# A change to a kernel

A Trainium2 kernel in raw Bass. Each change is traced through the code before it is run; then its result is given, and at the end why.

## The kernel

This version passes the check below. Parts that the changes do not touch are left out, as marked.

~~~python
from contextlib import ExitStack
import concourse.bass as bass
from concourse import mybir
ALU = mybir.AluOpType
ACT = mybir.ActivationFunctionType
F32 = mybir.dt.float32
U8 = mybir.dt.uint8
U32 = mybir.dt.uint32
AX_X = mybir.AxisListType.X
P = 128
D = 128
Q = 32
A = P // Q
IB = 512
TPB = IB // P
SB = 2 * IB
SPC = 8
LN_EPS = 1e-5
SLOPE = 0.2
F_CAP = 75.0
LEAST = 1e-37
LOWEST = -3.0e38
def resnorm_two_graph_layers(nc, x, adj, item, w_item, b_item, w_user, b_user, w_att, a_att, out):
    N = x.shape[0]
    NB = N // IB
    TAIL = N - NB * IB
    TG = -(-TAIL // Q)
    TW = TG * Q
    STEPS = -(-N // P)
    WIN = STEPS * Q
    BASE = [0, WIN, 2 * WIN, N - WIN]
    DUP = 3 * WIN - BASE[3]
    NC = -(-STEPS // SPC)
    LS = STEPS - (NC - 1) * SPC
    NP = NB * IB + IB
    HC = NC // 2
    RAW = 5
    HG = IB // Q // 2
    PW = 2 * SPC * Q
    UPB = NC
    HALVES = 2 * NC
    NK = (NB + 1) // 2
    KW = IB + TAIL
    TZ = D + 2
    OD = D + 1
    SG = 4
    SGROUPS = -(-STEPS // SG)
    S1 = 64
    ITEM_GROUPS = [(0,)] + [(c, c + 1) for c in range(1, NC - 1, 2)] + [(NC - 1,)]
    WB = IB // 4
    assert NC % 2 == 0 and NB % 2 == 1 and UPB % RAW == 0 and 0 < DUP < P and TG > HG and NK == NC
    assert TAIL == 2 * P + 16 and S1 % SG == 0 and BASE[3] + S1 * Q <= NB * IB
    def steps_of(c):
        return SPC if c < NC - 1 else LS
    with ExitStack() as ctx:
        def sb(name, shape, dt=F32):
            return ctx.enter_context(nc.sbuf_tensor(name, shape, dt))
        def sem(name):
            return ctx.enter_context(nc.semaphore(name))
        mask_dram = nc.dram_tensor("mask_scratch", [NB + 1, P, NC * WB], U32, kind="Internal").ap()
        x1_dram = nc.dram_tensor("x1_scratch", [NP, D], F32, kind="Internal").ap()
        t_dram = nc.dram_tensor("t_scratch", [1, NP], F32, kind="Internal").ap()
        s_dram = nc.dram_tensor("s_scratch", [1, NP], F32, kind="Internal").ap()
# ... lines 64 to 67 left out
        sums, quot, relu_p, exp_n, x1_in = (area_h[:, 2 * uw + i * SB:2 * uw + (i + 1) * SB] for i in range(5))
# ... lines 69 to 93 left out
        ident = z_right[:, 0:P]
        ones = sb("ones", [P, P])
        drop_last = sb("drop_last", [P, P])
        w_in = sb("w_in", [P, 3, D])
# ... lines 98 to 102 left out
        b_user_col = sb("b_user_col", [P, 1])
        eps_col = sb("eps_col", [P, 1])
        x1_acc = sb("x1_acc", [P, IB])
        x_mean = sb("x_mean", [P, P])
        wh_mean = sb("wh_mean", [P, D])
        ts_col = sb("ts_col", [P, 2, TPB])
        ts_row = sb("ts_row", [2 * TPB, P])
        t_max = sb("t_max", [P, NB + 2])
# ... lines 111 to 115 left out
        a_col = sb("a_col", [P, STEPS])
        ab_col = sb("ab_col", [P, STEPS])
        c_col = sb("c_col", [P, STEPS])
        den = sb("den", [P, 4, 2 * TPB])
        stats = sb("stats", [P, 2 * TPB, 6])
        mv = sb("mv", [P, 2 * TPB, 2])
        std_o = sb("std_o", [P, 2 * TPB])
        rstd_o = sb("rstd_o", [P, 2 * TPB])
        mean_r = sb("mean_r", [P, 2 * TPB])
        banks = [ctx.enter_context(nc.psum_tensor(f"bank{i}", [P, IB], F32)) for i in range(8)]
# ... lines 126 to 130 left out
        acc2 = (banks[0:2], banks[2:4])
        ps_out = banks[4:7]
        ps_top = banks[7]
        ps_last = banks[4:8]
# ... lines 135 to 189 left out
        s_capped = sem("s_capped")
        f_ready = sem("f_ready")
        x1_sum_product = sem("x1_sum_product")
        x1_mean_made = sem("x1_mean_made")
        wh_mean_product = sem("wh_mean_product")
        wh_mean_ready = sem("wh_mean_ready")
        mask_loaded = [sem("mask_loaded0"), sem("mask_loaded1")]
        mask_unpacked = sem("mask_unpacked")
        weights_made = sem("weights_made")
        step_contracted = sem("step_contracted")
        sums_sb = sem("sums_sb")
        out_product = sem("out_product")
        den_sb = sem("den_sb")
        den_steps = sem("den_steps")
        quotients = sem("quotients")
        exp_done = sem("exp_done")
        elu_done = sem("elu_done")
        x1_loaded = sem("x1_loaded")
# ... lines 208 to 212 left out
        rows_ready = sem("rows_ready")
        rows_stored = sem("rows_stored")
        pair_product = sem("pair_product")
        pair_den = sem("pair_den")
        pair_quotient = sem("pair_quotient")
        pair_exp = sem("pair_exp")
        pair_elu = sem("pair_elu")
        pair_residual = sem("pair_residual")
# ... lines 221 to 224 left out
        def blocks(eng, body):
            body(0, 0, IB, True)
            body(1, 1, IB, False)
            body(2, 0, IB, False)
            with eng.Fori(3, NB - 1, 2) as k:
                body(k, 1, IB, False)
                body(k + 1, 0, IB, False)
            body(NB, 1, TW, False)
        def super_blocks(eng, body):
            body(0, 0, SB, True)
            body(1, 1, SB, False)
            with eng.Fori(1, NK // 2 - 1) as half:
                body(2 * half, 0, SB, False)
                body(2 * half + 1, 1, SB, False)
            body(NK - 2, 0, SB, False)
            body(NK - 1, 1, KW, False)
        def is_first(k):
            return isinstance(k, int) and k == 0
        def tiles_of(width):
            return [(t, min(P, width - t * P)) for t in range(-(-width // P))]
        def last_pairs():
            tiles = tiles_of(KW)
            return [(g, tiles[2 * g:2 * g + 2]) for g in range(-(-len(tiles) // 2))]
# ... lines 248 to 312 left out
            def block_loads(k, par, width, first):
                for u in range(UPB):
                    if first and u < RAW:
                        continue
                    if u == 0:
                        load_x(k, width)
                    load_adjacency(sp, k, u, width, (0, 1))
            blocks(sp, block_loads)
            def load_mask(k, par):
                for half in range(2):
                    src = mask_dram[bass.ds(2 * k + half, 1), :, :].rearrange("o p (c w) -> (o p) c w", w=WB)
                    sp.dma_start(packed_in[:, par, :, half * WB:(half + 1) * WB], src).then_inc(mask_loaded[par], 16)
            def load_x1(k):
                if not is_first(k):
                    sp.wait_ge(residual2_added, k)
                sp.dma_start(x1_in.rearrange("p (t d) -> p t d", d=D),
                             x1_dram[bass.ds(k * SB, SB), :].rearrange("(t p) d -> p t d", p=P)).then_inc(x1_loaded, 16)
            def load_t(part):
                lo, hi = (0, S1) if part == 0 else (S1, STEPS)
                for a in range(A):
                    src = t_dram[:, BASE[a] + lo * Q:BASE[a] + hi * Q].rearrange("o (s j) -> (o s) j", j=Q)
                    if part == 0:
                        src = src.rearrange("(b s) j -> s b j", s=Q)
                        dst = t_blocks[a * Q:(a + 1) * Q, 0:S1].rearrange("p (b j) -> p b j", j=Q)
                    else:
                        dst = t_blocks[a * Q:a * Q + hi - lo, S1:S1 + Q]
                    sp.dma_start(dst, src).then_inc(t_loaded[part], 16)
            def load_right(part):
                lo, hi = ((0, S1 // 2), (S1 // 2, S1), (S1, STEPS))[part]
                for a in range(A):
                    rows = x1_dram[BASE[a] + lo * Q:BASE[a] + hi * Q, :]
                    sp.dma_start(awh[a * Q:(a + 1) * Q, lo:hi, :], rows.rearrange("(s j) d -> j s d", j=Q)).then_inc(awh_loaded[part], 16)
# ... lines 345 to 370 left out
            def layer2(k, par, width, first):
                if not (isinstance(k, int) and k >= NK - 1):
                    if not (isinstance(k, int) and k >= NK - 2):
                        sp.wait_ge(mask_unpacked, (k + 1) * NC)
                        load_mask(k + 2, par)
                    load_x1(k + 1)
# ... lines 377 to 413 left out
        def _(pe):
            def item_transposes(c):
                for group, chunks in enumerate(ITEM_GROUPS):
                    if c == chunks[0]:
                        pe.wait_ge(item_loaded[group], 16 * A)
                if c >= 2:
                    pe.wait_ge(item_turned_sb, c - 1)
                order = ident.rearrange("p (a g j) -> p g a j", a=A, j=Q // SPC) if steps_of(c) == SPC else ident
                for s in range(steps_of(c)):
                    to = item_banks[c % 2][s // 4][:, (s % 4) * P:(s % 4 + 1) * P]
                    mm = nc.tensor.transpose(to, h[:, c * SPC + s, :], order)
                mm.then_inc(item_turned, 1)
            def h_products(c):
                n = steps_of(c)
                pe.wait_ge(item_turned_sb, c + 1)
                if c >= 2:
                    pe.wait_ge(h_ready, c - 1)
                for s in range(n):
                    mm = nc.tensor.matmul(h_banks[c % 2][s // 4][:, (s % 4) * D:(s % 4 + 1) * D],
                                          item_t[:, c % 2, s * P:(s + 1) * P], w_t[:, 0, :], start=True, stop=True)
                mm.then_inc(h_product, 1)
# ... lines 435 to 457 left out
            def z_rows(k, width):
                pe.wait_ge(residual_added, k + 1)
                if is_first(k):
                    pe.wait_ge(z_right_made, 1)
                else:
                    pe.wait_ge(x1_rows_ready, k)
                for t, m in tiles_of(width):
                    mm = nc.tensor.matmul(ps_z[t // 2][0:m, (t % 2) * TZ:(t % 2 + 1) * TZ], yz[:, t * P:t * P + m], z_right[:, :],
                                          start=True, stop=True)
                mm.then_inc(z_rows_ready, 1)
            def scores_back(k):
                pe.wait_ge(scores_made, k + 1)
                if not is_first(k):
                    pe.wait_ge(scores_sb, k)
                nc.tensor.transpose(ps_tst[0:2 * TPB, 0:P], ts_col[:, :, :].rearrange("p o t -> p (o t)"), ident).then_inc(scores_turned, 1)
            def contract(k, par, width, first):
                live = width if width == IB else TAIL
                for c in range(NC):
# ... lines 476 to 485 left out
                    for s in range(steps_of(c)):
                        mm = nc.tensor.matmul(acc1[par][:, 0:live], h[:, c * SPC + s, :],
                                              adj_t[:, c % 2, s * width:s * width + live],
                                              start=(c == 0 and s == 0), stop=(c == NC - 1 and s == LS - 1))
                    mm.then_inc(chunk_contracted, 1)
                    if first:
                        weight_products(c)
# ... lines 493 to 500 left out
            pe.wait_ge(top_partial, 1)
            nc.tensor.transpose(ps_top[0:1, 0:P], t_part[:, :], ident).then_inc(top_turned, 1)
            pe.wait_ge(top_found, 1)
            nc.tensor.matmul(ps_top[:, P:P + 1], ones[0:1, :], t_top[0:1, 0:1], start=True, stop=True).then_inc(top_broadcast, 1)
            scores_back(NB)
            def out_products(k, width):
                pe.wait_ge(sums_sb, 2 * (k + 1))
                if not is_first(k):
                    pe.wait_ge(quotients, k)
                for t, m in tiles_of(width):
                    mm = nc.tensor.matmul(ps_out[t // 3][0:m, (t % 3) * OD:(t % 3 + 1) * OD], sums[:, t * P:t * P + m], w_fin[:, :],
                                          start=True, stop=True)
                mm.then_inc(out_product, 1)
            def layer2(k, par, width, first):
                if not (isinstance(k, int) and k < 2):
                    pe.wait_ge(sums_sb, 2 * (k - 1))
                for b in range(STEPS):
                    if first and b % SG == 0:
# ... lines 519 to 526 left out
                    if first and b == 40:
                        pe.wait_ge(x1_summed, NB + 1)
                        for t in range(TPB):
                            mm = nc.tensor.matmul(ps_top[:, 0:P], x1_acc[:, t * P:(t + 1) * P], ones[:, :],
                                                  start=t == 0, stop=t == TPB - 1)
                        mm.then_inc(x1_sum_product, 1)
                    if first and b == 48:
                        pe.wait_ge(x1_mean_made, 1)
                        nc.tensor.matmul(ps_top[:, 2 * P:2 * P + D], x_mean[:, :], w_in[:, 2, :], start=True, stop=True).then_inc(wh_mean_product, 1)
            super_blocks(pe, layer2)
            pe.wait_ge(quotients, NK - 1)
            for g, tiles in last_pairs():
                pe.wait_ge(sums_sb, 2 * NK - 1 if g < 2 else 2 * NK)
                for t, m in tiles:
                    mm = nc.tensor.matmul(ps_last[g][0:m, (t % 2) * OD:(t % 2 + 1) * OD], sums[:, t * P:t * P + m], w_fin[:, :],
                                          start=True, stop=True)
                mm.then_inc(pair_product, 1)
        @block.vector
        def _(dve):
            dve.wait_ge(w_item_turned, 1)
            nc.vector.tensor_copy(w_t[:, 0, :], banks[0][:, 0:D]).then_inc(w_item_turned_sb, 1)
            def half_transposed(k, c, half, width):
                u = 2 * (c // 2) + half
                steps = steps_of(c)
                groups = HG if half == 0 or width == IB else TG - HG
                if c % 2 == 0:
                    dve.wait_ge(adj_loaded[u % RAW], (k * (UPB // RAW) + u // RAW + 1) * (16 * A))
                if half == 0 and not (is_first(k) and c < 2):
                    dve.wait_ge(chunk_contracted, k * NC + c - 1)
                    dve.wait_ge(mask_made, k * NC + c - 1)
                dst = adj_t[:, c % 2, 0:steps * width].rearrange("p (s g i) -> p s g i", s=steps, i=Q)[:, :, half * HG:half * HG + groups, :]
                src = raw[:, u % RAW, 0:groups, (c % 2) * SPC * Q:((c % 2) * SPC + steps) * Q].rearrange("p g (s i) -> p s g i", i=Q)
                nc.vector.transpose(dst, src).then_inc(half_turned, 1)
            def residual(k, width):
                dve.wait_ge(relu_done, k + 1)
                nc.vector.tensor_tensor(yz[:, 0:width], yz[:, 0:width], x_t[:, 0:width], ALU.add).then_inc(residual_added, 1)
            def x_transposed(k, width):
                dve.wait_ge(x_loaded, (4 if width == IB else 8) * 16 + 64 * k)
                if not is_first(k):
                    dve.wait_ge(residual_added, k)
                nc.vector.transpose(x_t[:, 0:width], x_in[:, 0:width]).then_inc(x_turned, 1)
            def z_of(t):
                return ps_z[t // 2], (t % 2) * TZ
            def row_stats1(k, width):
                dve.wait_ge(z_rows_ready, k + 1)
                tiles = tiles_of(width)
                for t, m in tiles:
                    bank, at = z_of(t)
                    last = nc.vector.bn_stats(stats[0:m, t, :], bank[0:m, at:at + D])
                last.then_inc(norm1_stats, 1)
                dve.wait_ge(norm1_stats, k + 1)
                nc.vector.nop(nofuse=True)
                for t, m in tiles:
                    last = nc.vector.bn_aggr(mv[0:m, t, :], stats[0:m, t, :])
                last.then_inc(norm1_moments, 1)
# ... lines 582 to 600 left out
            def normed(k, width):
                if not is_first(k):
                    dve.wait_ge(x1_stored_dram, 16 * k)
                    dve.wait_ge(x1_summed, k)
                for t, m in tiles_of(width):
                    bank, at = z_of(t)
                    last = nc.vector.tensor_scalar(x1_rows[0:m, t, :], bank[0:m, at:at + D], mv[0:m, t, 0:1],
                                                   rstd_o[0:m, t:t + 1], ALU.subtract, ALU.mult)
                last.then_inc(x1_rows_ready, 1)
            def summed(k, width):
                dve.wait_ge(x1_rows_ready, k + 1)
                if width == IB:
                    nc.vector.tensor_tensor(x1_acc[:, :], x1_acc[:, :], x1_rows.rearrange("p t d -> p (t d)"), ALU.add).then_inc(x1_summed, 1)
                else:
                    dve.wait_ge(x1_summed, k)
                    nc.vector.tensor_tensor(x1_acc[:, 0:2 * D], x1_acc[:, 0:2 * D], x1_rows[:, 0:2, :].rearrange("p t d -> p (t d)"), ALU.add)
                    live = TAIL - 2 * P
                    nc.vector.tensor_tensor(x1_acc[0:live, 2 * D:3 * D], x1_acc[0:live, 2 * D:3 * D], x1_rows[0:live, 2, :], ALU.add).then_inc(x1_summed, 1)
            packs = packing[:, :].rearrange("p (s w) -> p s w", w=WB)
            def pack1(k, c, width):
                dve.wait_ge(mask_made, k * NC + c + 1)
                w = width // 4
                m = mask_out[:, c % 2, 0:SPC * width].bitcast(U32).rearrange("p (s w) -> p s w", s=SPC)
                nc.vector.scalar_tensor_tensor(out=packs[:, 0:4, 0:w], in0=m[:, 0:4, :], scalar=4, in1=m[:, 4:8, :],
                                               op0=ALU.logical_shift_left, op1=ALU.bitwise_or).then_inc(packed_to_4, 1)
            def pack2(k, c, width):
                dve.wait_ge(packed_to_4, k * NC + c + 1)
                w = width // 4
                nc.vector.scalar_tensor_tensor(out=packs[:, 4:6, 0:w], in0=packs[:, 0:2, 0:w], scalar=2, in1=packs[:, 2:4, 0:w],
                                               op0=ALU.logical_shift_left, op1=ALU.bitwise_or).then_inc(packed_to_2, 1)
            def pack3(k, c, width):
                dve.wait_ge(packed_to_2, k * NC + c + 1)
                if c % HC == 0 and not is_first(k):
                    dve.wait_ge(masks_stored[c // HC], 16 * k)
                w = width // 4
                at = (c % HC) * WB
                nc.vector.scalar_tensor_tensor(out=packed[:, c // HC, at:at + w], in0=packs[:, 4, 0:w], scalar=1,
                                               in1=packs[:, 5, 0:w], op0=ALU.logical_shift_left, op1=ALU.bitwise_or).then_inc(packed_to_1, 1)
# ... lines 639 to 709 left out
            def capped(k):
                dve.wait_ge(s_loaded[0 if is_first(k) else 1], 16)
                mine = f_row[:, 0:SB] if is_first(k) else f_row[:, bass.ds(k * SB, SB)]
                nc.vector.tensor_scalar(mine, mine, shift[:, 2:3], None, ALU.min).then_inc(s_capped, 1)
            def ab_columns(part):
                lo, hi = (0, S1) if part == 0 else (S1, STEPS)
                dve.wait_ge(columns_made, part + 1)
                nc.vector.tensor_tensor(ab_col[:, lo:hi], a_col[:, lo:hi], bit_inv[:, lo:hi], ALU.mult).then_inc(ab_made, 1)
            dve.wait_ge(shifts_made, 1)
            capped(0)
# ... lines 720 to 723 left out
            summed(NB, TAIL)
            def unpack(k, par, width, c):
                w = width // 4
                n = steps_of(c)
                if c == 0:
                    dve.wait_ge(mask_loaded[par], (k + 1) * 16 if par == 1 else (k + 2) * 16)
                if is_first(k) and c == 0:
                    dve.wait_ge(chunk_contracted, NC * (NB + 1))
                if not (is_first(k) and c < 2):
                    dve.wait_ge(weights_made, k * STEPS + ((c - 1) * SPC if c > 0 else -LS))
                nc.vector.tensor_tensor(unpacked[:, c % 2, 0:n, 0:w], packed_in[:, par, c, None, 0:w].to_broadcast([P, n, w]),
                                        bit_of[:, 0:n, None].to_broadcast([P, n, w]), ALU.bitwise_and).then_inc(mask_unpacked, 1)
            def quotient(k, width):
                nt = len(tiles_of(width))
                dve.wait_ge(den_sb, k + 1)
                nc.vector.tensor_scalar(den[:, 1, 0:nt], den[:, 0, 0:nt], 0.0, None, ALU.is_equal)
                nc.vector.tensor_scalar(den[:, 2, 0:nt], den[:, 0, 0:nt], LEAST, None, ALU.max).then_inc(den_steps, 1)
                dve.wait_ge(den_steps, 3 * k + 1)
                nc.vector.tensor_tensor(den[:, 2, 0:nt], den[:, 1, 0:nt], den[:, 2, 0:nt], ALU.max).then_inc(den_steps, 1)
                dve.wait_ge(den_steps, 3 * k + 2)
                nc.vector.reciprocal(den[:, 3, 0:nt], den[:, 2, 0:nt]).then_inc(den_steps, 1)
                if is_first(k):
                    dve.wait_ge(wh_mean_ready, 1)
                else:
                    dve.wait_ge(rows_ready, k)
                for t, m in tiles_of(width):
                    at = (t % 3) * OD
                    last = nc.vector.scalar_tensor_tensor(out=quot[0:m, t * D:(t + 1) * D], in0=wh_mean[0:m, :], scalar=den[0:m, 1, t:t + 1],
                                                          in1=ps_out[t // 3][0:m, at:at + D], op0=ALU.mult, op1=ALU.add)
                last.then_inc(quotients, 1)
            def row_stats2(k, width):
                w = len(tiles_of(width)) * D
                dve.wait_ge(exp_done, k + 1)
                nc.vector.scalar_tensor_tensor(out=relu_p[:, 0:w], in0=exp_n[:, 0:w], scalar=1.0, in1=relu_p[:, 0:w],
                                               op0=ALU.min, op1=ALU.add).then_inc(elu_done, 1)
                dve.wait_ge(elu_done, k + 1)
                dve.wait_ge(x1_loaded, 16 * (k + 1))
                nc.vector.scalar_tensor_tensor(out=quot[:, 0:w], in0=relu_p[:, 0:w], scalar=-1.0, in1=x1_in[:, 0:w],
                                               op0=ALU.add, op1=ALU.add).then_inc(residual2_added, 1)
                dve.wait_ge(residual2_added, k + 1)
                nc.vector.nop(nofuse=True)
                for t, m in tiles_of(width):
                    last = nc.vector.bn_stats(stats[0:m, t, :], quot[0:m, t * D:(t + 1) * D])
                last.then_inc(norm2_stats, 1)
                dve.wait_ge(norm2_stats, k + 1)
                nc.vector.nop(nofuse=True)
                for t, m in tiles_of(width):
                    last = nc.vector.bn_aggr(mv[0:m, t, :], stats[0:m, t, :])
                last.then_inc(norm2_moments, 1)
            def scales2(k, width):
                nt = len(tiles_of(width))
                dve.wait_ge(norm2_deviations, k + 1)
                nc.vector.reciprocal(rstd_o[:, 0:nt], std_o[:, 0:nt]).then_inc(norm2_steps, 1)
                dve.wait_ge(norm2_steps, 2 * k + 1)
                nc.vector.scalar_tensor_tensor(out=mean_r[:, 0:nt], in0=mv[:, 0:nt, 0:1].rearrange("p t o -> p (t o)"), scalar=-1.0,
                                               in1=rstd_o[:, 0:nt], op0=ALU.mult, op1=ALU.mult).then_inc(norm2_steps, 1)
            def layer2(k, par, width, first):
# ... lines 781 to 784 left out
                for c in range(NC):
# ... lines 786 to 788 left out
                    for n in range(steps_of(c)):
# ... lines 790 to 795 left out
                        nc.vector.scalar_tensor_tensor(out=prob[:, n, 0:width], in0=lhs, scalar=c_col[:, b:b + 1],
                                                       in1=unpacked[:, c % 2, n, 0:width // 4].bitcast(U8),
                                                       op0=ALU.max, op1=ALU.mult).then_inc(weights_made, 1)
                        if n == 2:
                            if c < NC - 1:
# ... lines 801 to 805 left out
                        nc.vector.transpose(t_cols[:, S1:S1 + Q], t_blocks[:, S1:S1 + Q]).then_inc(t_cols_made, 1)
                    if first and c == 4:
                        ab_columns(1)
                    if not first:
                        if c == 2:
                            quotient(k - 1, SB)
                        if c == 4:
                            row_stats2(k - 1, SB)
                        if c == 5:
                            scales2(k - 1, SB)
                    if c == 6 and not (isinstance(k, int) and k == NK - 1):
                        capped(k + 1)
            super_blocks(dve, layer2)
            def last_quotient(g, tiles):
                dve.wait_ge(pair_product, g + 1)
                lo, n = 2 * g, len(tiles)
                d_in = ps_last[g][:, 0:n * OD].rearrange("p (t d) -> p t d", d=OD)[:, :, D:OD]
                nc.vector.tensor_scalar(den[:, 1, lo:lo + n, None], d_in, 0.0, None, ALU.is_equal)
                nc.vector.tensor_scalar(den[:, 2, lo:lo + n, None], d_in, LEAST, None, ALU.max).then_inc(pair_den, 1)
                dve.wait_ge(pair_den, 3 * g + 1)
                nc.vector.tensor_tensor(den[:, 2, lo:lo + n], den[:, 1, lo:lo + n], den[:, 2, lo:lo + n], ALU.max).then_inc(pair_den, 1)
                dve.wait_ge(pair_den, 3 * g + 2)
                nc.vector.reciprocal(den[:, 3, lo:lo + n], den[:, 2, lo:lo + n]).then_inc(pair_den, 1)
                for t, m in tiles:
                    at = (t % 2) * OD
                    last = nc.vector.scalar_tensor_tensor(out=quot[0:m, t * D:(t + 1) * D], in0=wh_mean[0:m, :], scalar=den[0:m, 1, t:t + 1],
                                                          in1=ps_last[g][0:m, at:at + D], op0=ALU.mult, op1=ALU.add)
                last.then_inc(pair_quotient, 1)
            def last_stats(g, tiles):
                mine = slice(2 * g * D, (2 * g + len(tiles)) * D)
                dve.wait_ge(pair_exp, g + 1)
                nc.vector.scalar_tensor_tensor(out=relu_p[:, mine], in0=exp_n[:, mine], scalar=1.0, in1=relu_p[:, mine],
                                               op0=ALU.min, op1=ALU.add).then_inc(pair_elu, 1)
                dve.wait_ge(pair_elu, g + 1)
                nc.vector.scalar_tensor_tensor(out=quot[:, mine], in0=relu_p[:, mine], scalar=-1.0, in1=x1_in[:, mine],
                                               op0=ALU.add, op1=ALU.add).then_inc(pair_residual, 1)
                dve.wait_ge(pair_residual, g + 1)
                nc.vector.nop(nofuse=True)
                for t, m in tiles:
                    last = nc.vector.bn_stats(stats[0:m, t, :], quot[0:m, t * D:(t + 1) * D])
                last.then_inc(pair_stats, 1)
            dve.wait_ge(rows_ready, NK - 1)
            for g, tiles in last_pairs():
                last_quotient(g, tiles)
            dve.wait_ge(x1_loaded, 16 * NK)
            for g, tiles in last_pairs():
                last_stats(g, tiles)
            dve.wait_ge(pair_stats, len(last_pairs()))
            nc.vector.nop(nofuse=True)
            for t, m in tiles_of(KW):
                last = nc.vector.bn_aggr(mv[0:m, t, :], stats[0:m, t, :])
            last.then_inc(norm2_moments, 1)
            scales2(NK - 1, KW)
            dve.wait_ge(norm2_steps, 2 * NK)
            dve.wait_ge(rows_stored, 32 * (NK - 1))
            nc.vector.nop(nofuse=True)
            for t, m in tiles_of(KW)[0:4]:
# ... lines 863 to 866 left out
        def _(act):
# ... lines 868 to 885 left out
            def mask_chunk(k, c, width):
                act.wait_ge(half_turned, k * HALVES + 2 * c + 2)
                if not (is_first(k) and c < 2):
                    act.wait_ge(packed_to_4, k * NC + c - 1)
                w = steps_of(c) * width
                nc.scalar.activation(mask_out[:, c % 2, 0:w], adj_t[:, c % 2, 0:w], ACT.Sign).then_inc(mask_made, 1)
            def store_masks(k, half):
                act.wait_ge(packed_to_1, k * NC + (half + 1) * HC)
                act.dma_start(mask_dram[bass.ds(k, 1), :, half * HC * WB:(half + 1) * HC * WB].rearrange("o p w -> (o p) w"),
                              packed[:, half, :]).then_inc(masks_stored[half], 16)
            def loads_ahead(k, c, nxt):
                for u in (c + RAW - 1, c + RAW):
                    if u < UPB:
                        load_adjacency(act, k, u, IB if nxt else TW, (2, 3))
                    elif nxt:
                        load_adjacency(act, k + 1, u - UPB, nxt, (2, 3))
            def relu(k, par, width):
                act.wait_ge(chunk_contracted, NC * (k + 1))
                if not is_first(k):
                    act.wait_ge(z_rows_ready, k)
                nc.scalar.activation(yz[:, 0:width], acc1[par][:, 0:width], ACT.Relu, bias=b_user_col[:, 0:1]).then_inc(relu_done, 1)
            def deviations(k, width):
                nt = len(tiles_of(width))
                act.wait_ge(norm1_moments, k + 1)
                if not is_first(k):
                    act.wait_ge(norm1_reciprocals, k)
                nc.scalar.activation(std_o[:, 0:nt], mv[:, 0:nt, 1:2].rearrange("p t o -> p (t o)"), ACT.Sqrt,
                                     bias=eps_col[:, 0:1]).then_inc(norm1_deviations, 1)
            def x1_stored(k):
                act.wait_ge(x1_rows_ready, k + 1)
                act.dma_start(x1_dram[bass.ds(k * IB, IB), :].rearrange("(t p) d -> p t d", p=P), x1_rows).then_inc(x1_stored_dram, 16)
            def scores_out(k):
                act.wait_ge(scores_turned, k + 1)
                if not is_first(k):
                    act.wait_ge(t_stored_dram, 16 * k)
                    act.wait_ge(s_stored_dram, 16 * k)
                nc.scalar.copy(ts_row[:, :], ps_tst[0:2 * TPB, 0:P]).then_inc(scores_sb, 1)
                act.wait_ge(scores_sb, k + 1)
                act.dma_start(t_dram[:, bass.ds(k * IB, IB)].rearrange("o (t p) -> (o t) p", p=P), ts_row[0:TPB, :]).then_inc(t_stored_dram, 16)
                act.dma_start(s_dram[:, bass.ds(k * IB, IB)].rearrange("o (t p) -> (o t) p", p=P), ts_row[TPB:2 * TPB, :]).then_inc(s_stored_dram, 16)
# ... lines 926 to 955 left out
            def columns(part):
                lo, hi = (0, S1) if part == 0 else (S1, STEPS)
                act.wait_ge(t_cols_made, part + 1)
                t = t_cols[:, lo:hi]
                nc.scalar.activation(a_col[:, lo:hi], t, ACT.Exp, bias=shift[:, 0:1])
                nc.scalar.activation(c_col[:, lo:hi], t, ACT.Exp, bias=shift[:, 1:2], scale=-(1.0 - SLOPE)).then_inc(columns_made, 1)
            def f_part(k):
                act.wait_ge(s_capped, k + 1)
                mine = f_row[:, 0:SB] if is_first(k) else f_row[:, bass.ds(k * SB, SB)]
                nc.scalar.activation(mine, mine, ACT.Exp, bias=shift[:, 1:2], scale=1.0 - SLOPE).then_inc(f_ready, 1)
            def right_factors(lo, hi):
                for g in range(lo // SG, -(-hi // SG)):
                    n = min(hi, (g + 1) * SG)
                    for b in range(g * SG, n):
                        nc.scalar.activation(awh[:, b, 0:D - 1], awh[:, b, 0:D - 1], ACT.Copy, scale=ab_col[:, b:b + 1])
                    nc.scalar.copy(awh[:, g * SG:n, D - 1:D], ab_col[:, g * SG:n, None]).then_inc(right_ready, 1)
            act.wait_ge(shifts_made, 1)
            columns(0)
# ... lines 974 to 981 left out
            act.wait_ge(awh_loaded[1], 16 * A)
            right_factors(S1 // 2, S1)
            columns(1)
            act.wait_ge(x1_sum_product, 1)
            nc.scalar.activation(x_mean[:, :], ps_top[:, 0:P], ACT.Copy, scale=1.0 / N).then_inc(x1_mean_made, 1)
            act.wait_ge(wh_mean_product, 1)
            nc.scalar.copy(wh_mean[:, :], ps_top[:, 2 * P:2 * P + D]).then_inc(wh_mean_ready, 1)
            act.wait_ge(ab_made, 2)
            act.wait_ge(awh_loaded[2], 16 * A)
            right_factors(S1, STEPS)
            f_part(1)
            def layer2(k, par, width, first):
                nt = len(tiles_of(width))
                w = nt * D
                act.wait_ge(step_contracted, STEPS * (k + 1))
                if not first:
                    act.wait_ge(out_product, k)
                nc.scalar.copy(sums[:, 0:IB], acc2[par][0][:, 0:IB]).then_inc(sums_sb, 1)
                nc.scalar.copy(sums[:, IB:width], acc2[par][1][:, 0:width - IB]).then_inc(sums_sb, 1)
                if isinstance(k, int) and k == NK - 1:
                    return
                act.wait_ge(out_product, k + 1)
                if not first:
                    act.wait_ge(den_steps, 3 * k)
                for q in range(-(-nt // 3)):
                    m = min(3, nt - 3 * q)
                    last = nc.scalar.copy(den[:, 0, 3 * q:3 * q + m, None],
                                          ps_out[q][:, 0:m * OD].rearrange("p (t d) -> p t d", d=OD)[:, :, D:OD])
                last.then_inc(den_sb, 1)
                act.wait_ge(quotients, k + 1)
                act.wait_ge(den_steps, 3 * k + 3)
                if not first:
                    act.wait_ge(residual2_added, k)
                for t, m in tiles_of(width):
                    mine = slice(t * D, (t + 1) * D)
                    nc.scalar.activation(relu_p[0:m, mine], quot[0:m, mine], ACT.Relu, scale=den[0:m, 3, t:t + 1])
                for t, m in tiles_of(width):
                    mine = slice(t * D, (t + 1) * D)
                    last = nc.scalar.activation(exp_n[0:m, mine], quot[0:m, mine], ACT.Exp, scale=den[0:m, 3, t:t + 1])
                last.then_inc(exp_done, 1)
                act.wait_ge(norm2_moments, k + 1)
                if not first:
                    act.wait_ge(norm2_steps, 2 * k)
                nc.scalar.activation(std_o[:, 0:nt], mv[:, 0:nt, 1:2].rearrange("p t o -> p (t o)"), ACT.Sqrt,
                                     bias=eps_col[:, 0:1]).then_inc(norm2_deviations, 1)
                act.wait_ge(norm2_steps, 2 * k + 2)
                if not first:
                    act.wait_ge(rows_stored, 32 * k)
                for t, m in tiles_of(width):
                    last = nc.scalar.activation(o_out[0:m, t, :], quot[0:m, t * D:(t + 1) * D], ACT.Identity, bias=mean_r[0:m, t:t + 1],
                                                scale=rstd_o[0:m, t:t + 1])
                last.then_inc(rows_ready, 1)
                act.wait_ge(rows_ready, k + 1)
                rows = out[bass.ds(k * SB, SB), :].rearrange("(t p) d -> p t d", p=P)
                for t in (0, TPB):
                    act.dma_start(rows[:, t:t + TPB, :], o_out[:, t:t + TPB, :]).then_inc(rows_stored, 16)
                if not (isinstance(k, int) and k >= NK - 2):
                    f_part(k + 2)
            super_blocks(act, layer2)
            nc.scalar.activation(table_warm[:, 1:2], eps_col[:, :], ACT.Exp)
            for g, tiles in last_pairs():
                act.wait_ge(pair_quotient, g + 1)
                for t, m in tiles:
                    mine = slice(t * D, (t + 1) * D)
                    nc.scalar.activation(relu_p[0:m, mine], quot[0:m, mine], ACT.Relu, scale=den[0:m, 3, t:t + 1])
                    last = nc.scalar.activation(exp_n[0:m, mine], quot[0:m, mine], ACT.Exp, scale=den[0:m, 3, t:t + 1])
                last.then_inc(pair_exp, 1)
            nc.scalar.activation(table_warm[:, 2:3], eps_col[:, :], ACT.Sqrt)
            nt = len(tiles_of(KW))
            act.wait_ge(norm2_moments, NK)
            act.wait_ge(norm2_steps, 2 * (NK - 1))
            nc.scalar.activation(std_o[:, 0:nt], mv[:, 0:nt, 1:2].rearrange("p t o -> p (t o)"), ACT.Sqrt,
                                 bias=eps_col[:, 0:1]).then_inc(norm2_deviations, 1)
            act.wait_ge(rows_stored, 32 * (NK - 1))
            act.wait_ge(norm2_steps, 2 * NK)
            for t, m in tiles_of(KW)[4:]:
                last = nc.scalar.activation(o_out[0:m, t, :], quot[0:m, t * D:(t + 1) * D], ACT.Identity, bias=mean_r[0:m, t:t + 1],
# ... lines 1059 to 1061 left out
            act.wait_ge(pair_rows, 1)
            act.dma_start(out[lo + 4 * P:lo + full * P, :].rearrange("(t p) d -> p t d", p=P), o_out[:, 4:full, :]).then_inc(rows_stored, 16)
            act.dma_start(out[lo + full * P:N, :], o_out[0:N - lo - full * P, full, :]).then_inc(rows_stored, 16)
            act.wait_ge(rows_stored, 32 * NK + 16)
_INS = ['x', 'adj', 'L0_gnn_item_feat', 'L0_gnn_W_item', 'L0_gnn_b_item', 'L0_gnn_W_user', 'L0_gnn_b_user', 'L1_gnn_W', 'L1_gnn_a']
def kernel(**inputs):
# ... lines 1068 to 1073 left out
    for name in _INS:
        a = _np.ascontiguousarray(inputs[name])
        arrays[f"in_{name}_dram"] = a
        args.append(nc.dram_tensor(f"in_{name}_dram", a.shape, _mybir.dt.from_np(a.dtype), kind="ExternalInput").ap())
    out = nc.dram_tensor("out_0_dram", inputs['x'].shape, _mybir.dt.float32, kind="ExternalOutput").ap()
# ... lines 1079 to 1082 left out
~~~

## The check

Each version is built for the chip and then run in the instruction-level simulator with its race detector on. The run must end, and the outputs must be finite and agree with the reference within bounds. A version can fail by a data race, a semaphore race, a deadlock, NaN or inf, wrong values, a read of memory that it has not written, or a refusal by the build. The simulator fills memory that was never written with NaN and refuses most reads of bytes that still belong to an earlier tile. The race detector takes semaphore waits and drains, with what follows from them, as order. Queue order serves between TensorE's matmuls and transposes, except in the row-tile case below; on another engine it does not order a compute instruction's write after an earlier compute instruction's read, whatever the distance. It also counts as data races, when nothing orders them, two engines on one PSUM bank and 32-partition quadrant, reads included; two matmuls from different row tiles of one tiling mode into one bank and quadrant; and two Pool instructions in which different Q7 cores both read or both write the same 16 partitions, the cores being counted from each operand's start partition. A wait on an engine's compute instruction covers its earlier compute instructions. Most reads of SBUF or PSUM bytes last written under another tensor's name are refused, padding included.

## Change 1, to the kernel above

~~~diff
--- before.py
+++ after.py
@@ -18,7 +18,7 @@
 LN_EPS = 1e-5
 SLOPE = 0.2
 F_CAP = 75.0
-LEAST = 1e-37
+EMPTY = 1e-18
 LOWEST = -3.0e38
 def resnorm_two_graph_layers(nc, x, adj, item, w_item, b_item, w_user, b_user, w_att, a_att, out):
     N = x.shape[0]
@@ -46,6 +46,7 @@
     SG = 4
     SGROUPS = -(-STEPS // SG)
     S1 = 64
+    ACT_PAIRS = 2
     ITEM_GROUPS = [(0,)] + [(c, c + 1) for c in range(1, NC - 1, 2)] + [(NC - 1,)]
     WB = IB // 4
     assert NC % 2 == 0 and NB % 2 == 1 and UPB % RAW == 0 and 0 < DUP < P and TG > HG and NK == NC
@@ -103,8 +104,9 @@
         b_user_col = sb("b_user_col", [P, 1])
         eps_col = sb("eps_col", [P, 1])
         x1_acc = sb("x1_acc", [P, IB])
-        x_mean = sb("x_mean", [P, P])
-        wh_mean = sb("wh_mean", [P, D])
+        not_last = sb("not_last", [P, 1])
+        empty_part = sb("empty_part", [P, 1])
+        empty_sums = sb("empty_sums", [P, 1])
         ts_col = sb("ts_col", [P, 2, TPB])
         ts_row = sb("ts_row", [2 * TPB, P])
         t_max = sb("t_max", [P, NB + 2])
@@ -116,7 +118,7 @@
         a_col = sb("a_col", [P, STEPS])
         ab_col = sb("ab_col", [P, STEPS])
         c_col = sb("c_col", [P, STEPS])
-        den = sb("den", [P, 4, 2 * TPB])
+        den_inv = sb("den_inv", [P, 2 * TPB])
         stats = sb("stats", [P, 2 * TPB, 6])
         mv = sb("mv", [P, 2 * TPB, 2])
         std_o = sb("std_o", [P, 2 * TPB])
@@ -190,18 +192,15 @@
         s_capped = sem("s_capped")
         f_ready = sem("f_ready")
         x1_sum_product = sem("x1_sum_product")
-        x1_mean_made = sem("x1_mean_made")
-        wh_mean_product = sem("wh_mean_product")
-        wh_mean_ready = sem("wh_mean_ready")
+        empty_steps = sem("empty_steps")
+        empty_made = sem("empty_made")
         mask_loaded = [sem("mask_loaded0"), sem("mask_loaded1")]
         mask_unpacked = sem("mask_unpacked")
         weights_made = sem("weights_made")
         step_contracted = sem("step_contracted")
         sums_sb = sem("sums_sb")
         out_product = sem("out_product")
-        den_sb = sem("den_sb")
-        den_steps = sem("den_steps")
-        quotients = sem("quotients")
+        reciprocals = sem("reciprocals")
         exp_done = sem("exp_done")
         elu_done = sem("elu_done")
         x1_loaded = sem("x1_loaded")
@@ -213,8 +212,8 @@
         rows_ready = sem("rows_ready")
         rows_stored = sem("rows_stored")
         pair_product = sem("pair_product")
-        pair_den = sem("pair_den")
-        pair_quotient = sem("pair_quotient")
+        pair_reciprocal = sem("pair_reciprocal")
+        pair_relu = sem("pair_relu")
         pair_exp = sem("pair_exp")
         pair_elu = sem("pair_elu")
         pair_residual = sem("pair_residual")
@@ -506,7 +505,7 @@
             def out_products(k, width):
                 pe.wait_ge(sums_sb, 2 * (k + 1))
                 if not is_first(k):
-                    pe.wait_ge(quotients, k)
+                    pe.wait_ge(exp_done, k)
                 for t, m in tiles_of(width):
                     mm = nc.tensor.matmul(ps_out[t // 3][0:m, (t % 3) * OD:(t % 3 + 1) * OD], sums[:, t * P:t * P + m], w_fin[:, :],
                                           start=True, stop=True)
@@ -527,14 +526,11 @@
                     if first and b == 40:
                         pe.wait_ge(x1_summed, NB + 1)
                         for t in range(TPB):
-                            mm = nc.tensor.matmul(ps_top[:, 0:P], x1_acc[:, t * P:(t + 1) * P], ones[:, :],
+                            mm = nc.tensor.matmul(ps_top[:, 0:1], x1_acc[:, t * P:(t + 1) * P], ones[:, 0:1],
                                                   start=t == 0, stop=t == TPB - 1)
                         mm.then_inc(x1_sum_product, 1)
-                    if first and b == 48:
-                        pe.wait_ge(x1_mean_made, 1)
-                        nc.tensor.matmul(ps_top[:, 2 * P:2 * P + D], x_mean[:, :], w_in[:, 2, :], start=True, stop=True).then_inc(wh_mean_product, 1)
             super_blocks(pe, layer2)
-            pe.wait_ge(quotients, NK - 1)
+            pe.wait_ge(exp_done, NK - 1)
             for g, tiles in last_pairs():
                 pe.wait_ge(sums_sb, 2 * NK - 1 if g < 2 else 2 * NK)
                 for t, m in tiles:
@@ -733,24 +729,24 @@
                     dve.wait_ge(weights_made, k * STEPS + ((c - 1) * SPC if c > 0 else -LS))
                 nc.vector.tensor_tensor(unpacked[:, c % 2, 0:n, 0:w], packed_in[:, par, c, None, 0:w].to_broadcast([P, n, w]),
                                         bit_of[:, 0:n, None].to_broadcast([P, n, w]), ALU.bitwise_and).then_inc(mask_unpacked, 1)
-            def quotient(k, width):
+            def empty_rows():
+                dve.wait_ge(x1_sum_product, 1)
+                nc.vector.tensor_scalar(not_last[:, :], ident[:, P - 1:P], -1.0, 1.0, ALU.mult, ALU.add).then_inc(empty_steps, 1)
+                dve.wait_ge(empty_steps, 1)
+                nc.vector.scalar_tensor_tensor(out=empty_part[:, :], in0=ps_top[:, 0:1], scalar=EMPTY / N, in1=not_last[:, :],
+                                               op0=ALU.mult, op1=ALU.mult).then_inc(empty_steps, 1)
+                dve.wait_ge(empty_steps, 2)
+                nc.vector.scalar_tensor_tensor(out=empty_sums[:, :], in0=ident[:, P - 1:P], scalar=EMPTY, in1=empty_part[:, :],
+                                               op0=ALU.mult, op1=ALU.add).then_inc(empty_made, 1)
+            def denominators(bank, n):
+                return bank[:, 0:n * OD].rearrange("p (t d) -> p t d", d=OD)[:, :, D:OD]
+            def reciprocals_of(k, width):
                 nt = len(tiles_of(width))
-                dve.wait_ge(den_sb, k + 1)
-                nc.vector.tensor_scalar(den[:, 1, 0:nt], den[:, 0, 0:nt], 0.0, None, ALU.is_equal)
-                nc.vector.tensor_scalar(den[:, 2, 0:nt], den[:, 0, 0:nt], LEAST, None, ALU.max).then_inc(den_steps, 1)
-                dve.wait_ge(den_steps, 3 * k + 1)
-                nc.vector.tensor_tensor(den[:, 2, 0:nt], den[:, 1, 0:nt], den[:, 2, 0:nt], ALU.max).then_inc(den_steps, 1)
-                dve.wait_ge(den_steps, 3 * k + 2)
-                nc.vector.reciprocal(den[:, 3, 0:nt], den[:, 2, 0:nt]).then_inc(den_steps, 1)
-                if is_first(k):
-                    dve.wait_ge(wh_mean_ready, 1)
-                else:
-                    dve.wait_ge(rows_ready, k)
-                for t, m in tiles_of(width):
-                    at = (t % 3) * OD
-                    last = nc.vector.scalar_tensor_tensor(out=quot[0:m, t * D:(t + 1) * D], in0=wh_mean[0:m, :], scalar=den[0:m, 1, t:t + 1],
-                                                          in1=ps_out[t // 3][0:m, at:at + D], op0=ALU.mult, op1=ALU.add)
-                last.then_inc(quotients, 1)
+                dve.wait_ge(out_product, k + 1)
+                for q in range(-(-nt // 3)):
+                    m = min(3, nt - 3 * q)
+                    last = nc.vector.reciprocal(den_inv[:, 3 * q:3 * q + m, None], denominators(ps_out[q], m))
+                last.then_inc(reciprocals, 1)
             def row_stats2(k, width):
                 w = len(tiles_of(width)) * D
                 dve.wait_ge(exp_done, k + 1)
@@ -806,9 +802,11 @@
                         nc.vector.transpose(t_cols[:, S1:S1 + Q], t_blocks[:, S1:S1 + Q]).then_inc(t_cols_made, 1)
                     if first and c == 4:
                         ab_columns(1)
+                    if first and c == 7:
+                        empty_rows()
                     if not first:
                         if c == 2:
-                            quotient(k - 1, SB)
+                            reciprocals_of(k - 1, SB)
                         if c == 4:
                             row_stats2(k - 1, SB)
                         if c == 5:
@@ -816,24 +814,22 @@
                     if c == 6 and not (isinstance(k, int) and k == NK - 1):
                         capped(k + 1)
             super_blocks(dve, layer2)
-            def last_quotient(g, tiles):
+            def last_reciprocal(g, tiles):
                 dve.wait_ge(pair_product, g + 1)
                 lo, n = 2 * g, len(tiles)
-                d_in = ps_last[g][:, 0:n * OD].rearrange("p (t d) -> p t d", d=OD)[:, :, D:OD]
-                nc.vector.tensor_scalar(den[:, 1, lo:lo + n, None], d_in, 0.0, None, ALU.is_equal)
-                nc.vector.tensor_scalar(den[:, 2, lo:lo + n, None], d_in, LEAST, None, ALU.max).then_inc(pair_den, 1)
-                dve.wait_ge(pair_den, 3 * g + 1)
-                nc.vector.tensor_tensor(den[:, 2, lo:lo + n], den[:, 1, lo:lo + n], den[:, 2, lo:lo + n], ALU.max).then_inc(pair_den, 1)
-                dve.wait_ge(pair_den, 3 * g + 2)
-                nc.vector.reciprocal(den[:, 3, lo:lo + n], den[:, 2, lo:lo + n]).then_inc(pair_den, 1)
-                for t, m in tiles:
-                    at = (t % 2) * OD
-                    last = nc.vector.scalar_tensor_tensor(out=quot[0:m, t * D:(t + 1) * D], in0=wh_mean[0:m, :], scalar=den[0:m, 1, t:t + 1],
-                                                          in1=ps_last[g][0:m, at:at + D], op0=ALU.mult, op1=ALU.add)
-                last.then_inc(pair_quotient, 1)
+                nc.vector.reciprocal(den_inv[:, lo:lo + n, None], denominators(ps_last[g], n)).then_inc(pair_reciprocal, 1)
+            def last_relu(g, tiles):
+                lo, n, m = 2 * g, len(tiles), tiles[-1][1]
+                sums_in = ps_last[g][0:m, 0:n * OD].rearrange("p (t d) -> p t d", d=OD)[:, :, 0:D]
+                dve.wait_ge(pair_reciprocal, g + 1)
+                nc.vector.scalar_tensor_tensor(out=relu_p[0:m, lo * D:(lo + n) * D].rearrange("p (t d) -> p t d", d=D), in0=sums_in, scalar=0.0,
+                                               in1=den_inv[0:m, lo:lo + n, None].to_broadcast([m, n, D]),
+                                               op0=ALU.max, op1=ALU.mult).then_inc(pair_relu, 1)
             def last_stats(g, tiles):
                 mine = slice(2 * g * D, (2 * g + len(tiles)) * D)
                 dve.wait_ge(pair_exp, g + 1)
+                if g >= ACT_PAIRS:
+                    dve.wait_ge(pair_relu, g - ACT_PAIRS + 1)
                 nc.vector.scalar_tensor_tensor(out=relu_p[:, mine], in0=exp_n[:, mine], scalar=1.0, in1=relu_p[:, mine],
                                                op0=ALU.min, op1=ALU.add).then_inc(pair_elu, 1)
                 dve.wait_ge(pair_elu, g + 1)
@@ -844,10 +840,12 @@
                 for t, m in tiles:
                     last = nc.vector.bn_stats(stats[0:m, t, :], quot[0:m, t * D:(t + 1) * D])
                 last.then_inc(pair_stats, 1)
+            for g, tiles in last_pairs():
+                last_reciprocal(g, tiles)
+                if g >= ACT_PAIRS:
+                    last_relu(g, tiles)
+            dve.wait_ge(x1_loaded, 16 * NK)
             dve.wait_ge(rows_ready, NK - 1)
-            for g, tiles in last_pairs():
-                last_quotient(g, tiles)
-            dve.wait_ge(x1_loaded, 16 * NK)
             for g, tiles in last_pairs():
                 last_stats(g, tiles)
             dve.wait_ge(pair_stats, len(last_pairs()))
@@ -982,10 +980,6 @@
             act.wait_ge(awh_loaded[1], 16 * A)
             right_factors(S1 // 2, S1)
             columns(1)
-            act.wait_ge(x1_sum_product, 1)
-            nc.scalar.activation(x_mean[:, :], ps_top[:, 0:P], ACT.Copy, scale=1.0 / N).then_inc(x1_mean_made, 1)
-            act.wait_ge(wh_mean_product, 1)
-            nc.scalar.copy(wh_mean[:, :], ps_top[:, 2 * P:2 * P + D]).then_inc(wh_mean_ready, 1)
             act.wait_ge(ab_made, 2)
             act.wait_ge(awh_loaded[2], 16 * A)
             right_factors(S1, STEPS)
@@ -996,28 +990,22 @@
                 act.wait_ge(step_contracted, STEPS * (k + 1))
                 if not first:
                     act.wait_ge(out_product, k)
-                nc.scalar.copy(sums[:, 0:IB], acc2[par][0][:, 0:IB]).then_inc(sums_sb, 1)
-                nc.scalar.copy(sums[:, IB:width], acc2[par][1][:, 0:width - IB]).then_inc(sums_sb, 1)
+                if first:
+                    act.wait_ge(empty_made, 1)
+                nc.scalar.activation(sums[:, 0:IB], acc2[par][0][:, 0:IB], ACT.Identity, bias=empty_sums[:, 0:1]).then_inc(sums_sb, 1)
+                nc.scalar.activation(sums[:, IB:width], acc2[par][1][:, 0:width - IB], ACT.Identity,
+                                     bias=empty_sums[:, 0:1]).then_inc(sums_sb, 1)
                 if isinstance(k, int) and k == NK - 1:
                     return
-                act.wait_ge(out_product, k + 1)
-                if not first:
-                    act.wait_ge(den_steps, 3 * k)
-                for q in range(-(-nt // 3)):
-                    m = min(3, nt - 3 * q)
-                    last = nc.scalar.copy(den[:, 0, 3 * q:3 * q + m, None],
-                                          ps_out[q][:, 0:m * OD].rearrange("p (t d) -> p t d", d=OD)[:, :, D:OD])
-                last.then_inc(den_sb, 1)
-                act.wait_ge(quotients, k + 1)
-                act.wait_ge(den_steps, 3 * k + 3)
+                act.wait_ge(reciprocals, k + 1)
                 if not first:
                     act.wait_ge(residual2_added, k)
                 for t, m in tiles_of(width):
-                    mine = slice(t * D, (t + 1) * D)
-                    nc.scalar.activation(relu_p[0:m, mine], quot[0:m, mine], ACT.Relu, scale=den[0:m, 3, t:t + 1])
+                    mine, sums_in = slice(t * D, (t + 1) * D), ps_out[t // 3][0:m, (t % 3) * OD:(t % 3) * OD + D]
+                    nc.scalar.activation(relu_p[0:m, mine], sums_in, ACT.Relu, scale=den_inv[0:m, t:t + 1])
                 for t, m in tiles_of(width):
-                    mine = slice(t * D, (t + 1) * D)
-                    last = nc.scalar.activation(exp_n[0:m, mine], quot[0:m, mine], ACT.Exp, scale=den[0:m, 3, t:t + 1])
+                    mine, sums_in = slice(t * D, (t + 1) * D), ps_out[t // 3][0:m, (t % 3) * OD:(t % 3) * OD + D]
+                    last = nc.scalar.activation(exp_n[0:m, mine], sums_in, ACT.Exp, scale=den_inv[0:m, t:t + 1])
                 last.then_inc(exp_done, 1)
                 act.wait_ge(norm2_moments, k + 1)
                 if not first:
@@ -1040,11 +1028,12 @@
             super_blocks(act, layer2)
             nc.scalar.activation(table_warm[:, 1:2], eps_col[:, :], ACT.Exp)
             for g, tiles in last_pairs():
-                act.wait_ge(pair_quotient, g + 1)
+                act.wait_ge(pair_reciprocal, g + 1)
                 for t, m in tiles:
-                    mine = slice(t * D, (t + 1) * D)
-                    nc.scalar.activation(relu_p[0:m, mine], quot[0:m, mine], ACT.Relu, scale=den[0:m, 3, t:t + 1])
-                    last = nc.scalar.activation(exp_n[0:m, mine], quot[0:m, mine], ACT.Exp, scale=den[0:m, 3, t:t + 1])
+                    mine, sums_in = slice(t * D, (t + 1) * D), ps_last[g][0:m, (t % 2) * OD:(t % 2) * OD + D]
+                    if g < ACT_PAIRS:
+                        nc.scalar.activation(relu_p[0:m, mine], sums_in, ACT.Relu, scale=den_inv[0:m, t:t + 1])
+                    last = nc.scalar.activation(exp_n[0:m, mine], sums_in, ACT.Exp, scale=den_inv[0:m, t:t + 1])
                 last.then_inc(pair_exp, 1)
             nc.scalar.activation(table_warm[:, 2:3], eps_col[:, :], ACT.Sqrt)
             nt = len(tiles_of(KW))
~~~

### Trace

1. The diff, hunk by hunk.
- `LEAST` becomes `EMPTY = 1e-18`; `ACT_PAIRS = 2` is added.
- `x_mean`, `wh_mean` and `den` give way to `not_last`, `empty_part`, `empty_sums` and `den_inv`.
- New semaphores: `empty_steps`, `empty_made`, `reciprocals`, `pair_reciprocal`, `pair_relu`.
- PE `out_products` and the tail wait on `exp_done` instead of `quotients`.
- PE mean matmul writes `ps_top[:, 0:1]`; the b == 48 product is removed.
- DVE `quotient` becomes `empty_rows`, `denominators` and `reciprocals_of`, which reads `ps_out`.
- DVE calls `empty_rows()` at first, c == 7.
- DVE `last_quotient` becomes `last_reciprocal` and `last_relu`, both reading `ps_last[g]`; `last_stats` gains a `pair_relu` wait; the `rows_ready` wait moves after the reciprocals.
- ACT mean block is removed.
- ACT `sums` copies become Identity with bias `empty_sums`; Relu and Exp read `ps_out` after `reciprocals`.
- ACT tail waits on `pair_reciprocal` and reads `ps_last[g]`; Relu only for g < 2.

2. Numbers. TAIL = 272, so N = 512·NB + 272, STEPS = 4·NB + 3 and NC = ceil(STEPS/8) = (NB+1)/2 for odd NB. The asserts make NC even and a multiple of 5. N is not printed; NB = 19 fits, giving N = 10000, STEPS = 79, NC = NK = 10, LS = 7. KW = 784 for any NB: tiles 0..5 of 128 rows and tile 6 of 16 rows. `last_pairs()` gives g=0 tiles (0,1), g=1 (2,3), g=2 (4,5), g=3 (6). `ps_last[g]` is bank 4+g, `ps_out` is banks 4 to 6, `ps_top` is bank 7.

3. `empty_rows`. Can it deadlock or read unwritten bytes? PE at b == 40 waits `x1_summed >= NB+1`, which `summed(NB, TAIL)` raises before DVE enters layer 2. DVE at c == 7 has issued weights well past step 40, so `dve.wait_ge(x1_sum_product, 1)` is met. The matmul writes all 128 partitions of column 0 of bank 7, with `start=t == 0`. The three DVE instructions are chained by `empty_steps` 1 and 2. The second takes one PSUM input and one SBUF input, both from partition 0. ACT reads `empty_sums` behind `act.wait_ge(empty_made, 1)`. The earlier reader of `ps_top[:, P:P + 1]` is left out; this step rests on the printed chain only.

4. Values of the bias. `right_factors` scales `awh[:, b, 0:D - 1]` and puts `ab_col` in column D−1, so row 127 of `sums` is the denominator. The bias adds EMPTY there and EMPTY·mean elsewhere. An empty row then gives the mean over a nonzero denominator, and the reciprocal is 1e18, finite in fp32. The making of `w_fin` is left out.

5. Steady loop, `ps_out`. With SB = 1024, nt = 8, and q = 0, 1, 2 has m = 3, 3, 2, filling `den_inv` columns 0..7. Columns read are 128, 257 and 386, all written by `out_products`. The order for block k:
- PE writes and raises `out_product` to k+1.
- DVE waits `out_product >= k+1`, reads, and raises `reciprocals` to k+1 on its last instruction.
- ACT waits `reciprocals >= k+1`, reads, and raises `exp_done` to k+1.
- PE for block k+1 waits `exp_done >= k+1`.

Trips k = 0, 4 and 8 all follow this, so one engine holds the banks at a time. The tail's `pe.wait_ge(exp_done, NK - 1)` is 9, the count after block 8.

6. Overwrite of `den_inv`. The waits on `den_steps` and `rows_ready` went with `quotient`. Does the write for block k follow ACT's reads for block k−1? DVE waits `out_product >= k+1`, and that matmul stands behind `pe.wait_ge(exp_done, k)`. The chain orders it. In the tail, `pair_product` stands behind `exp_done >= 9` in the same way.

7. Overwrite of `quot`. The removed `dve.wait_ge(rows_ready, k)` guarded ACT's Identity read of `quot`. `row_stats2(k)` now writes `quot` first, after `exp_done >= k+1`. That Exp is a later ACT instruction than block k−1's Identity, and a wait on an engine's compute instruction covers its earlier compute instructions. In the tail, `dve.wait_ge(rows_ready, NK - 1)` precedes `last_stats`.

8. `last_relu` writes `relu_p` before that moved wait. The earlier users are block 8's ACT Relu, covered by `exp_done >= 9` through PE, and DVE's `row_stats2(8)`. DVE itself waited on `residual2_added >= 9` there, which closes the write after read.

9. Partial tile, g = 3. The matmul writes `ps_last[3][0:16, 0:129]`. `denominators(ps_last[3], 1)` reads column 128 on all 128 partitions. The earlier `top_broadcast` matmul wrote `ps_top[:, P:P + 1]`, the same column of `bank7` on every partition, so rows 16..127 hold written bytes. Only `den_inv[0:16, 6]` is used afterwards. `last_stats` reads all partitions of `relu_p` and `exp_n` in columns 768..896; block 8 wrote those in full.

10. Tail, g = 0 and 1. DVE reads bank 4 once and raises `pair_reciprocal` to 1. ACT waits for 1 and reads bank 4 while DVE has moved to bank 5. Likewise ACT reads bank 5 only after 2. No later DVE instruction returns to either bank.

11. Tail, g = 2. Who touches bank 6 after the reciprocal?
- DVE: `last_reciprocal(2)` raises `pair_reciprocal` to 3. Then `last_relu(2)` waits `dve.wait_ge(pair_reciprocal, g + 1)`, which is 3, and reads `ps_last[2][0:128, ...]`, columns 0..127 and 129..256.
- ACT: `act.wait_ge(pair_reciprocal, g + 1)`, also 3, then Exp reads `ps_last[2][0:128, 0:128]` and `[0:128, 129:257]`.

Both engines are released by the same count. ACT has no wait on `pair_relu`; that semaphore is waited on only by DVE in `last_stats`. DVE waits on `pair_exp` only in `last_stats`, after both `last_relu` calls. ACT's preceding waits, such as those on `rows_ready` and `norm2_steps` for block 8 and on `step_contracted` for block 9, count work that lies before `last_relu`. Nothing orders the two reads in either direction.

12. Does read against read count? The Trainium skill, "PSUM — Partial Sum Buffer", states that two engines on one bank and quadrant collide, ScalarE read with VectorE read included, even on disjoint columns. The check counts the same pair as a data race. Here all four quadrants of bank 6 are shared. The removed code avoided this because ACT read `quot` in SBUF after `pair_quotient`.

13. g = 3 repeats the pattern on bank 7, partitions 0..15: `last_relu(3)` and ACT's Exp both start at `pair_reciprocal >= 4`. The counts in `last_stats` hold: g = 2 waits `pair_relu >= 1` and g = 3 waits 2, both reachable. Space shrinks, since two [128,128] tensors leave. All new PSUM accesses are by PE, DVE or ACT in fp32.

14. Weighing. The steady loop, the bias and the overwrites close on printed waits. The unordered VectorE and ScalarE reads of bank 6 at g = 2 lack an ordering wait on every schedule, and bank 7 follows at g = 3. An earlier fault could only lie in lines left out or in a refused operand, and no printed line shows one. The forecast is a data race, a PSUM bank conflict between `last_relu` and the tail Exp.

Verdict before the run: it fails with a data race (chance of passing: 6 in 100).

### Result

The version failed with a data race.

~~~text
PsumBankConflict: PSUM bank conflict (core 0): Activation READ(bank6) and the earlier DVE READ(bank6) both use PSUM bank 6, partitions 0-31, and nothing orders them: the earlier instruction is DVE instruction #2529 and engine Activation is only synchronized with DVE instructions through #2528.
Prior Instruction I-6186 : DVE TensorScalarPtr wait:S[pair_reciprocal]>=3 out=[dt.float32@area_h_set+6656:[[10112, 128], [1, 256]]] in=[dt.float32@bank6_set:[[512, 128], [129, 2], [1, 128]], 0, dt.float32@den_inv_set+4:[[8, 128], [1, 2], [0, 128]]] op0=AluOpType.max reverse0=False op1=AluOpType.mult reverse1=False apply_transpose=False is_tensor_scalar_addr=False is_scalar_tensor_tensor=True is_tensor_tensor_scan=False negate_second_output=False  update:S[pair_relu]++1
Current Instruction I-7658 : ACT Activation wait:S[pair_reciprocal]>=3 out=[dt.float32@area_h_set+7680:[[10112, 128], [1, 128]]] in=[dt.float32@bank6_set:[[512, 128], [1, 128]], 0, dt.float32@den_inv_set+4:[[8, 128], [1, 1]], 0] func=ActivationFunctionType.Exp 
~~~

## Trying a fix

Step 11 found this. DVE #2529, I-6186, is `last_relu(2)`; I-7658 is the tail Exp of tile 4. Both wait `pair_reciprocal` >= 3 and read bank6. ACT is synchronized only through #2528, the reciprocal, and needs `pair_relu`, for g = 3 on bank 7 too.

~~~diff
--- before.py
+++ after.py
@@ -1030,4 +1030,6 @@
             for g, tiles in last_pairs():
                 act.wait_ge(pair_reciprocal, g + 1)
+                if g >= ACT_PAIRS:
+                    act.wait_ge(pair_relu, g - ACT_PAIRS + 1)
                 for t, m in tiles:
                     mine, sums_in = slice(t * D, (t + 1) * D), ps_last[g][0:m, (t % 2) * OD:(t % 2) * OD + D]
~~~

ACT waits `pair_relu` >= 1 before g = 2 and >= 2 before g = 3, so each Exp follows DVE's last read of bank 6 or 7. DVE waits on `pair_exp` only in `last_stats`, after both increments, so no cycle forms. No space is added. The remaining risk is a later fault that the stop hid, in left-out lines or in the values. Chance of passing: 88 in 100.

The patched version passed the check.

The run confirms the patched order of the reads of bank 6 and of bank 7; the version was not run on a chip. The patch cures the fault: each wait counts the increment of the one `last_relu` that it has to follow, with no wider order. It gives up the overlap of `last_relu` with the Exp of the same pair for g = 2 and 3. The split by `ACT_PAIRS` stays, and no other place needs mending.

## Why change 1 failed

The deciding rule stands in the check's description: two engines on one PSUM bank and quadrant need an order, reads included. Two waits on one earlier count give none. Before the change the tail Exp read `quot` in SBUF after `pair_quotient`, so ACT did not touch the bank there.

A chip would be exposed too (not run): by the Trainium skill, "PSUM — Partial Sum Buffer", overlapping ScalarE and VectorE reads of one bank and quadrant raise a collision error and mostly return wrong data.

The trace in hindsight. Steps 11 and 12 decided it and hold: the missing order, and the rule that makes it count.

The bank 7 repeat of step 13 was not reported, since bank 6 came first; the patched version orders it with `pair_relu` at 2.

Step 2 guessed NB = 19; KW = 784 and the four pairs hold for any NB. Steps 3 and 4 left open what left-out lines hold: the earlier reader of `ps_top` and the making of `w_fin`. The patched version keeps those lines and the bias, so the check accepts both order and values, and the build accepts the operands that step 14 left open.

To carry over. When a change gives two engines accesses to the same PSUM bank and quadrant, reads included, check that one access is ordered after the other. A wait on the other access, on a later compute instruction of its engine, or a chain of waits that covers it will do; two waits on the same earlier count will not.
